# A change to a kernel

A Trainium2 kernel in raw Bass. Each change is traced through the code before it is run; then its result is given, and at the end why.

## The inputs

The reference program's inputs, by name, type and shape:

~~~text
x: float32 [32, 64, 512]
ctx_4096: float32 [32, 64, 512]
mask_1x1xSxS2_ff0: float32 [1, 1, 64, 64]
g_xattn: float32 [1]
g_ffn: float32 [1]
L0_xattn_Wq: float32 [4096, 512]
L0_xattn_Wk: float32 [1024, 512]
L0_xattn_Wv: float32 [1024, 512]
L0_xattn_Wo: float32 [512, 4096]
L0_xattn_q_norm_w: float32 [128]
L0_xattn_k_norm_w: float32 [128]
L0_ffn_gate_w: float32 [16, 512]
L0_ffn_w_gate_up: float32 [16, 256, 512]
L0_ffn_w_down: float32 [16, 512, 128]
L0_ffn_shared_w_gate_up: float32 [1024, 512]
L0_ffn_shared_w_down: float32 [512, 512]
~~~

## The kernel

This version passes the check below. Parts that the changes do not touch are left out, as marked.

~~~python
from contextlib import ExitStack
import concourse.bass as bass
from concourse import mybir
F32 = mybir.dt.float32
F32R = mybir.dt.float32r
BF16 = mybir.dt.bfloat16
I32 = mybir.dt.int32
U32 = mybir.dt.uint32
ALU = mybir.AluOpType
ACT = mybir.ActivationFunctionType
AX = mybir.AxisListType.X
P = 128
B, S, D = 32, 64, 512
T = B * S
KD = D // P
H, KVH, HD = 32, 8, 128
HG = H // KVH
NT = T // P
CT = 2 * P
NC = T // CT
CB = CT // S
STEPS = KVH * NC
E, EI = 16, 128
SI = 512
NB = (2 * T + E * (P - 1)) // P + 1
NBX = NB + 2
EPS = 1e-5
def build(nc, x, ctxT, wk, wv, w_att, w_shd, mask, g_x, g_f, q_w, k_w, gate, w_gu, w_dn, out):
    kbuf = nc.dram_tensor("kbuf", [STEPS, P, CT], F32, kind="Internal").ap()
    vbuf = nc.dram_tensor("vbuf", [STEPS, P, CT], F32, kind="Internal").ap()
    h2buf = nc.dram_tensor("h2buf", [T, D], F32, kind="Internal").ap()
    ybuf = nc.dram_tensor("ybuf", [NB * P, D], F32, kind="Internal").ap()
    slotbuf = nc.dram_tensor("slotbuf", [NB * P, 1], I32, kind="Internal").ap()
# ... lines 34 to 37 left out
    with ExitStack() as ctx:
        def sb(name, shape, dt=F32, stack=ctx):
            return stack.enter_context(nc.sbuf_tensor(name, shape, dt))
        def sem(name):
            return ctx.enter_context(nc.semaphore(name))
        ident = sb("ident", [P, P])
        mhalf = sb("mhalf", [P, 16])
        maskb = sb("maskb", [P, S])
# ... lines 46 to 61 left out
        with ExitStack() as a:
            W = [[sb(f"w{p}{'hl'[q]}", [P, 4096], F32R, a) for q in range(2)] for p in range(2)]
# ... lines 64 to 77 left out
            vo = sb("vo", [P, KVH * HD], F32, a)
            kn = sb("kn", [P, KVH, HD], F32, a)
            ko = sb("ko", [P, KVH, P], F32, a)
            ksq = sb("ksq", [P, 2, 4, HD], F32, a)
            kss = sb("kss", [P, KVH], F32, a)
            kv_ = sb("kv_", [P, KVH], F32, a)
            kr = sb("kr", [P, KVH], F32, a)
            xt = [sb(f"xt{q}", [P, D], F32, a) for q in range(2)]
            h1 = sb("h1", [P, D], F32, a)
            st1 = sb("st1", [P, 6], F32, a)
            mv1 = sb("mv1", [P, 2], F32, a)
            ve1 = sb("ve1", [P, 1], F32, a)
            rs1 = sb("rs1", [P, 1], F32, a)
        with ExitStack() as a:
            qs = sb("qs", [P, 2, CB, 2, S], F32, a)
            sq = sb("sq", [P, 2, CB, 2, S], F32, a)
            pb = sb("pb", [P, 8, S], F32, a)
            sqb = sb("sqb", [P, 3, 2, CB, 2, S], BF16, a)
            pt = [sb(f"pt{'hl'[q]}", [P, 4, P], F32R, a) for q in range(2)]
            ah = sb("ah", [P, 2, HG, 2, S], F32R, a)
            al = sb("al", [P, 2, HG, 2, S], F32R, a)
            kt = sb("kt", [P, CB, S], F32, a)
            vt = sb("vt", [P, 2, HD], F32, a)
            wraw = sb("wraw", [P, 512], F32, a)
            vhl = [sb(f"vt{'hl'[q]}", [P, 2, HD], F32R, a) for q in range(2)]
            onec = sb("onec", [P, 1], BF16, a)
            qv = sb("qv", [P, 8], F32, a)
            qr = sb("qr", [P, 8], F32, a)
            mx = sb("mx", [P, 8], F32, a)
            sm = sb("sm", [P, 8], F32, a)
            rc = sb("rc", [P, 8], F32, a)
        with ExitStack() as a:
            xt3 = [sb(f"xt3{q}", [P, D], F32, a) for q in range(2)]
            h2 = [sb(f"h2{q}", [P, D], F32, a) for q in range(4)]
            lgT = sb("lgT", [E, T], F32, a)
            draw = sb("draw", [P, 4 * D], F32, a)
            g_hi = sb("g_hi", [P, KD, P], F32R, a)
# ... lines 115 to 142 left out
        PS = [ctx.enter_context(nc.psum_tensor(f"ps{q}", [P, 512], F32)) for q in range(8)]
# ... lines 144 to 158 left out
        s_done, s_scaled, s_masked, s_max, s_sub, s_exp, s_sum, s_rcp, p_ready = (
            sem("s_done"), sem("s_scaled"), sem("s_masked"), sem("s_max"), sem("s_sub"), sem("s_exp"),
            sem("s_sum"), sem("s_rcp"), sem("p_ready"))
        sq_pool, sq_b1, sq_r, sq_b2, sq_b3, v_split, pT_hi = (
            sem("sq_pool"), sem("sq_b1"), sem("sq_r"), sem("sq_b2"), sem("sq_b3"), sem("v_split"), sem("pT_hi"))
        pT_done, pT_evac, pv_done, a_hi, a_lo, o_done, acc_done = (
            sem("pT_done"), sem("pT_evac"), sem("pv_done"), sem("a_hi"), sem("a_lo"), sem("o_done"),
            sem("acc_done"))
# ... lines 167 to 190 left out
        def _(sp):
            for s in (v_stored, k_stored, *y_st, *h2_stored):
                sp.sem_inc(s, 16)
            for j, g in enumerate((g_x, g_f)):
                sp.dma_start(gcol[:, j:j + 1], g.to_broadcast([P, 1])).then_inc(setup_in, 16)
            sp.dma_start(qkw[:, 0:1], q_w).then_inc(setup_in, 16)
            sp.dma_start(qkw[:, 1:2], k_w).then_inc(setup_in, 16)
# ... lines 198 to 200 left out
            for j in range(4):
                src = (wk, wv)[j // 2][:, (j % 2) * 2048:(j % 2 + 1) * 2048]
                sp.dma_start(accf[:, j * 2048:(j + 1) * 2048], src).then_inc(kvw_in[j], 16)
            sp.dma_start(xt[0][:], x[0]).then_inc(x_in, 16)
            for n in range(NT):
# ... lines 206 to 222 left out
                sp.dma_start(k_st[n // 2, n % 2], ko[:]).then_inc(k_stored, 16)
            sp.wait_ge(v_stored, 16 * NT + 16)
            sp.wait_ge(k_stored, 16 * NT + 16)
            sp.wait_ge(w_hi, 8)
            sp.wait_ge(w_lo, 8)
            sp.dma_start(kt[:].rearrange("p b t -> p (b t)"), kbuf[0]).then_inc(kt_in, 16)
            sp.dma_start(vt[:].rearrange("p b t -> p (b t)"), vbuf[0]).then_inc(vt_in, 16)
            sp.dma_start(wraw[:], w_att[NC]).then_inc(wr_in, 16)
            with sp.Fori(0, STEPS - 1) as i:
                sp.wait_ge(s_done, i + 1)
                sp.dma_start(kt[:].rearrange("p b t -> p (b t)"), kbuf[i + 1]).then_inc(kt_in, 16)
                sp.wait_ge(w_hi, i + 9)
                sp.wait_ge(w_lo, i + 9)
                sp.dma_start(wraw[:], w_att[i + 1 + NC]).then_inc(wr_in, 16)
                sp.wait_ge(v_split, 2 * i + 2)
                sp.dma_start(vt[:].rearrange("p b t -> p (b t)"), vbuf[i + 1]).then_inc(vt_in, 16)
            sp.wait_ge(s_done, STEPS)
            sp.dma_start(kt[:].rearrange("p b t -> p (b t)"), kbuf[0]).then_inc(kt_in, 16)
            sp.wait_ge(p_ready, STEPS + 1)
            sp.wait_ge(a_lo, 2 * STEPS)
            sp.wait_ge(o_done, 2 * STEPS)
            sp.wait_ge(w_lo, STEPS + 8)
            sp.dma_start(graw[:], gate).then_inc(g_in, 16)
            sp.dma_start(draw[:], w_shd).then_inc(shd_in, 16)
            sp.dma_start(slotbuf.rearrange("(p b) o -> p (b o)", p=P), zi[:]).then_inc(zero_st, 16)
            for n in range(NT):
                if n >= 1:
                    sp.wait_ge(x3_in, 16 * n)
                if n >= 2:
                    sp.wait_ge(x1_done, n - 1)
                sp.dma_start(xt3[n % 2][:], x[n]).then_inc(x3_in, 16)
            with sp.Fori(0, NT // 4) as m:
                for q in range(4):
                    sp.wait_ge(h2_done, 4 * m + q + 1)
                    sp.dma_start(h2_t[4 * m + q], h2[q][:]).then_inc(h2_stored[q], 16)
            for q in range(4):
                sp.wait_ge(h2_stored[q], 16 * (NT // 4) + 16)
            sp.wait_ge(shd_lo, 1)
            sp.wait_ge(slot_ok, 1)
            sp.dma_start(wdn[:], w_dn.rearrange("e p n -> p e n")).then_inc(wdn_in, 16)
            def load_gate_up(c):
                sp.wait_ge(gu_done, 8 * c + 8)
                sp.dma_start(wgu[:, bass.ds(4 * c, 4), :],
                             w_gu[bass.ds(4 * c, 4)].rearrange("e p n -> p e n")).then_inc(wgu_in, 16)
# ... lines 267 to 282 left out
        def _(pool):
            pool.memset(mhalf[:], -0.5).then_inc(pool_const, 1)
            pool.memset(ident[:], 0.0).then_inc(ident_ok, 1)
            pool.wait_ge(ident_ok, 1)
            pool.affine_select(out=ident[:], in_=ident[:], compare_op=ALU.not_equal, fill=1.0, base=0,
                               pattern=[[-1, P]], channel_multiplier=1).then_inc(ident_ok, 1)
            pool.memset(zi[:], 0).then_inc(pool_const, 1)
# ... lines 290 to 310 left out
            def split_squares(j):
                flat = lambda t: t.rearrange("p b h s -> p (b h s)")
                part = [flat(sqb[:, z, 0]) for z in range(3)]
                pool.wait_ge(q_sq, 2 * j + 1)
                pool.wait_ge(ss_done, j + 1)
                pool.sem_inc(pool_mark, 1)
                pool.tensor_copy(part[0], flat(sq[:, 0])).then_inc(sq_pool, 1)
                pool.wait_ge(sq_pool, 4 * j + 1)
                pool.tensor_tensor(flat(sq[:, 0]), flat(sq[:, 0]), part[0], ALU.subtract).then_inc(sq_pool, 1)
                pool.wait_ge(sq_pool, 4 * j + 2)
                pool.sem_inc(pool_mark, 1)
                pool.tensor_copy(part[1], flat(sq[:, 0])).then_inc(sq_pool, 1)
                pool.wait_ge(sq_pool, 4 * j + 3)
                pool.tensor_tensor(part[2], flat(sq[:, 0]), part[1], ALU.subtract).then_inc(sq_pool, 1)
            def inverse_root(j):
                pool.wait_ge(q_var, j + 1)
                pool.tensor_tensor(qr[:], qv[:], mhalf[:, 0:8], ALU.pow).then_inc(q_rt, 1)
            with pool.Fori(0, STEPS) as j:
                split_squares(j)
                pool.wait_ge(vt_in, 16 * j + 16)
# ... lines 331 to 333 left out
                pool.wait_ge(v_split, 2 * j + 1)
                pool.tensor_tensor(vhl[1][:], vt[:], vhl[0][:], ALU.subtract).then_inc(v_split, 1)
                inverse_root(j)
            split_squares(STEPS)
            inverse_root(STEPS)
            pool.wait_ge(var3, 1)
            pool.tensor_tensor(rs3[:], ve3[:], mhalf[:, 0:NT], ALU.pow).then_inc(rt3, 1)
# ... lines 341 to 348 left out
                pool.wait_ge(h2_stored[q], 16 * (NT // 4) + 16)
            pool.wait_ge(gu_done, 32)
            with pool.Fori(0, NBX // 2) as m:
                for q in range(2):
                    b = 2 * m + q
                    pool.wait_ge(xgT_done, b + 1)
                    pool.tensor_copy(icur[q][:], sidx[:, bass.ds(b, 1)]).then_inc(ic_ok, 1)
                    pool.wait_ge(ic_ok, b + 1)
                    pool.sem_inc(pool_mark, 1)
                    pool.indirect_dma_start(xg[q][:], None, h2buf,
                                            bass.IndirectOffsetOnAxis(icur[q][:, 0:1], 0)).then_inc(xg_in[q], 16)
            pool.wait_ge(y_st[0], 16 * (NB // 2) + 16)
            pool.wait_ge(y_st[1], 16 * (NB // 2) + 16)
            for n in range(NT):
                pool.wait_ge(add2, n + 1)
                for s, (y, y_in) in enumerate(((y1, y1_in), (y2, y2_in))):
                    pool.indirect_dma_start(y[n % 2][:], None, ybuf,
                                            bass.IndirectOffsetOnAxis(sli[:, s, n:n + 1], 0)).then_inc(y_in[n % 2], 16)
        def split_product(pe, dst, l_hi, l_lo, r_hi, r_lo, first, last):
            pe.matmul(dst, l_hi, r_lo, start=first, stop=False)
            pe.matmul(dst, l_lo, r_hi, start=False, stop=False)
            return pe.matmul(dst, l_hi, r_hi, start=False, stop=last)
        @block.tensor
        def _(pe):
            pe.wait_ge(ident_ok, 2)
            pe.sem_inc(xgT_done, 2)
            pe.sem_inc(ss_done, 1)
            pe.sem_inc(pv_done, 2)
            def kv_half(j, cp, tt):
                for k in range(KD):
                    w = slice((j % 2) * 2048 + k * 512, (j % 2) * 2048 + (k + 1) * 512)
                    ts = slice(tt * P, (tt + 1) * P)
                    mm = split_product(pe, PS[j][:], c_hi[cp][:, k, ts], c_lo[cp][:, k, ts],
                                       W[j // 2][0][:, w], W[j // 2][1][:, w], k == 0, k == KD - 1)
                return mm
            with pe.Fori(0, NC // 2) as m:
                for cp in range(2):
                    for tt in range(2):
# ... lines 387 to 396 left out
                        for k in range(KD):
                            mm = pe.transpose(PS[6][:, k * P:(k + 1) * P], h1[:, k * P:(k + 1) * P], ident[:])
                        mm.then_inc(hT_done, 1)
                        for j in range(2):
# ... lines 401 to 403 left out
                        for j in range(2):
                            pe.wait_ge(kn_done, 2 * n + 3 + j)
                            pe.wait_ge(kT_evac, 2 * n + 1 + j)
                            for q in range(4):
                                mm = pe.transpose(PS[4 + j][:, q * P:(q + 1) * P], kn[:, 4 * j + q, :], ident[:])
                            mm.then_inc(kT_done, 1)
            def q_head(hp, h, chunk, w):
                for k in range(KD):
                    c0 = k * 512 + (2 * hp + h) * P
                    hc = [hT[:, bass.ds(chunk, 1), x_, k, :].rearrange("p a t -> p (a t)") for x_ in range(2)]
                    mm = split_product(pe, PS[hp][:, h * CT:(h + 1) * CT], w[0][:, c0:c0 + P],
                                       w[1][:, c0:c0 + P], hc[0], hc[1], k == 0, k == KD - 1)
                return mm
            def scores(j):
                pe.wait_ge(q_copy, 2 * j + 2)
                pe.wait_ge(kt_in, 16 * j + 16)
                for hp in range(2):
                    for b in range(CB):
                        for h in range(2):
                            mm = pe.matmul(PS[3][h * S:(h + 1) * S, (CB * hp + b) * S:(CB * hp + b + 1) * S],
                                           qs[:, hp, b, h], kt[:, b, :], start=True, stop=True)
                mm.then_inc(s_done, 1)
            def q_sums(j):
                pe.wait_ge(sq_pool, 4 * j + 4)
                pe.wait_ge(sq_b1, j + 1)
                pe.wait_ge(sq_b2, j + 1)
                pe.wait_ge(sq_b3, j + 1)
                for hp in range(2):
                    for b in range(CB):
                        for z in range(3):
                            mm = pe.matmul(PS[2][:, CB * hp + b:CB * hp + b + 1],
                                           sqb[:, z, hp, b].rearrange("p h s -> p (h s)"), onec[:],
                                           start=(z == 0), stop=(z == 2))
                mm.then_inc(ss_done, 1)
            def project_out(i, bp, w_o, heads):
                if heads[0] == 0:
                    pe.wait_ge(acc_done, 2 * i + 1 + bp)
                for h in heads:
                    c0 = 2048 + h * 512
                    lh, ll = (t[:, bp, h].rearrange("p b s -> p (b s)") for t in (ah, al))
                    mm = split_product(pe, PS[6 + bp][:], lh, ll, w_o[0][:, c0:c0 + 512],
                                       w_o[1][:, c0:c0 + 512], h == 0, h == HG - 1)
                if heads[-1] == HG - 1:
                    mm.then_inc(o_done, 1)
            def step(i, chunk_q, w_q, w_o, q_ready, o_ready):
                if q_ready is not None:
                    pe.wait_ge(w_lo, q_ready)
                pe.wait_ge(q_sq, 2 * i + 1)
                q_head(0, 0, chunk_q, w_q)
                q_head(0, 1, chunk_q, w_q).then_inc(q_done, 1)
                pe.wait_ge(q_sq, 2 * i + 2)
                pe.wait_ge(sq_b1, i + 1)
                q_head(1, 0, chunk_q, w_q)
                pe.wait_ge(p_ready, i + 1)
                for m in range(4):
                    src = pb[:, CB * (m // 2) + 2 * (m % 2):CB * (m // 2) + 2 * (m % 2) + 2, :]
                    mm = pe.transpose(PS[2][:, m * P:(m + 1) * P], src.rearrange("p b s -> p (b s)"), ident[:])
                mm.then_inc(pT_done, 1)
                q_head(1, 1, chunk_q, w_q).then_inc(q_done, 1)
                pe.wait_ge(pT_hi, i + 1)
                pe.wait_ge(pT_evac, i + 1)
                pe.wait_ge(v_split, 2 * i + 2)
                for b2 in range(2):
                    rows = slice(b2 * S, (b2 + 1) * S)
                    for bp in range(2):
                        probs = [t[rows].rearrange("p (h b) q -> p b h q", b=2)[:, bp] for t in pt]
                        mm = split_product(pe, PS[4 + b2][:, bp * 256:(bp + 1) * 256], vhl[0][rows, bp, :],
                                           vhl[1][rows, bp, :], probs[0], probs[1], True, True)
                    mm.then_inc(pv_done, 1)
                scores(i + 1)
                pe.wait_ge(w_lo, o_ready)
                pe.wait_ge(a_hi, 2 * i + 2)
                pe.wait_ge(a_lo, 2 * i + 2)
                project_out(i, 0, w_o, (0, 1, 2))
                q_sums(i + 1)
                project_out(i, 0, w_o, (3,))
                project_out(i, 1, w_o, (0, 1, 2, 3))
            pe.wait_ge(w_lo, 4)
            for hp in range(2):
                q_head(hp, 0, 0, W[0])
                q_head(hp, 1, 0, W[0]).then_inc(q_done, 1)
            scores(0)
            pe.wait_ge(acc_zero, 1)
            q_sums(0)
            with pe.Fori(0, KVH // 2) as gg:
                for p in range(2):
                    i0 = 2 * NC * gg + NC * p
                    with pe.Fori(0, NC - 1) as t:
                        step(i0 + t, t + 1, W[p], W[p], None, i0 + 8)
                    step(i0 + NC - 1, 0, W[1 - p], W[p], i0 + 12, i0 + 8)
            with pe.Fori(0, NT // 4) as m:
                for q in range(4):
                    pe.wait_ge(h2_done, 4 * m + q + 1)
                    for k in range(KD):
                        mm = pe.transpose(PS[q][:, k * P:(k + 1) * P], h2[q][:, k * P:(k + 1) * P], ident[:])
                    mm.then_inc(h2T_done, 1)
            pe.wait_ge(h2T_hi, NT)
# ... lines 501 to 509 left out
            for n in range(NT):
                mm = pe.transpose(PS[0][:, n * E:(n + 1) * E], lgT[:, n * P:(n + 1) * P], ident[0:E, 0:E])
            mm.then_inc(lgt_done, 1)
            pe.wait_ge(rank_in, 1)
# ... lines 514 to 517 left out
            def gate_up(c, it):
                pe.wait_ge(act_f, 4 * c + it + 1)
                for u in range(2):
                    for k in range(KD):
                        c0 = k * 2 * SI + u * SI + it * P
                        mm = split_product(pe, PS[2 * (it % 2) + u][:], W[0][0][:, c0:c0 + P],
                                           W[0][1][:, c0:c0 + P], hT[:, bass.ds(2 * c, 2), 0, k, :],
                                           hT[:, bass.ds(2 * c, 2), 1, k, :], k == 0, k == KD - 1)
                    mm.then_inc(gu_done, 1)
            def down(c, it):
                pe.wait_ge(act_lo, 4 * c + it + 1)
                for tl in range(4):
                    if it == 0:
                        pe.wait_ge(sh_done, 4 * c + tl + 1)
                    c0 = it * 512
                    mm = split_product(pe, PS[4 + tl][:], W[1][1][:, c0 + tl * P:c0 + (tl + 1) * P],
                                       W[1][1][:, 2048 + c0 + tl * P:2048 + c0 + (tl + 1) * P],
                                       W[1][0][:, c0:c0 + 512], W[1][0][:, 2048 + c0:2048 + c0 + 512],
                                       it == 0, it == 3)
                    if it == 3:
                        mm.then_inc(dn_done, 1)
            def shared(c):
                for it in range(3):
                    gate_up(c, it)
                down(c, 0)
                gate_up(c, 3)
                for it in range(1, 4):
                    down(c, it)
# ... lines 546 to 549 left out
            pe.wait_ge(sh_done, 16)
            pe.transpose(PS[7][:, 0:NB], srowf[:], ident[0:NB, 0:NB]).then_inc(srowT, 1)
            pe.wait_ge(sidx_ok, 1)
            shared(3)
            def expert_T(b, q):
                pe.wait_ge(xg_in[q], 8 * (b - q) + 16)
                for k in range(KD):
                    mm = pe.transpose(PS[q][:, k * P:(k + 1) * P], xg[q][:, k * P:(k + 1) * P], ident[:])
                mm.then_inc(xgT_done, 1)
            def expert_gate_up(b, q):
                e = pe.value_load(ebi[0:1, bass.ds(b, 1)], min_val=0, max_val=E - 1)
                pe.wait_ge(xgT_evac, b + 1)
                for k in range(KD):
                    mm = pe.matmul(PS[2 + q][:, 0:2 * EI], xgT[q][:, k, :],
                                   wgu[:, bass.ds(e, 1), k * 2 * EI:(k + 1) * 2 * EI].rearrange("p a n -> p (a n)"),
                                   start=(k == 0), stop=(k == KD - 1))
                mm.then_inc(eg_done, 1)
            def expert_down(b, q):
                e = pe.value_load(ebi[0:1, bass.ds(b, 1)], min_val=0, max_val=E - 1)
                pe.wait_ge(eT_evac, b + 1)
                pe.wait_ge(ye_ok, b + 1)
                pe.matmul(PS[5 + q][:], acteT[:], wdn[:, bass.ds(e, 1), :].rearrange("p a n -> p (a n)"),
                          start=True, stop=True).then_inc(ed_done, 1)
# ... lines 573 to 578 left out
            with pe.Fori(0, NB // 2) as m:
                for q in range(2):
                    b = 2 * m + q
                    expert_T(b + 2, q)
                    pe.wait_ge(e_act, b + 1)
                    pe.transpose(PS[4][:, 0:P], acte[:], ident[:]).then_inc(eT_done, 1)
                    expert_gate_up(b + 1, 1 - q)
                    expert_down(b, q)
        @block.scalar
        def _(act):
# ... lines 589 to 592 left out
            act.wait_ge(ctx_in, 16)
            act.copy(c_hi[0][:], craw[:]).then_inc(ctx_hi, 1)
            for j in range(4):
                act.wait_ge(kvw_in[j], 16)
                act.copy(W[j // 2][0][:, (j % 2) * 2048:(j % 2 + 1) * 2048],
                         accf[:, j * 2048:(j + 1) * 2048]).then_inc(kvw_hi, 1)
            act.wait_ge(const_dve, 1)
            with act.Fori(0, NC // 2) as m:
                for cp in range(2):
                    for tt in range(2):
                        c = 2 * m + cp
                        n = 4 * m + 2 * cp + tt
                        if tt == 1:
                            act.wait_ge(ctx_in, 16 * c + 32)
                            act.copy(c_hi[1 - cp][:], craw[:]).then_inc(ctx_hi, 1)
                        for j in range(2):
                            act.wait_ge(k_done, 2 * n + 1 + j)
                            act.activation(ksq[:, j].rearrange("p g d -> p (g d)"), PS[j][:],
                                           ACT.Square).then_inc(k_sq, 1)
                        act.wait_ge(hT_done, n + 1)
                        act.copy(hT[:, bass.ds(c, 1), 0, :, tt * P:(tt + 1) * P].rearrange("p a k t -> p (a k) t"),
                                 PS[6][:].rearrange("p (k t) -> p k t", k=KD)).then_inc(hT_hi, 1)
                        act.wait_ge(v_stored, 16 * n + 16)
                        for j in range(2):
                            act.wait_ge(v_done, 2 * n + 1 + j)
                            act.copy(vo[:, j * 512:(j + 1) * 512], PS[2 + j][:]).then_inc(v_evac, 1)
                        act.wait_ge(k_stored, 16 * n + 16)
                        for j in range(2):
# ... lines 621 to 623 left out
            act.wait_ge(w0_in, 16)
            for s in range(8):
                act.copy(W[0][0][:, s * 512:(s + 1) * 512], accf[:, s * 512:(s + 1) * 512]).then_inc(w_hi, 1)
            act.wait_ge(v_stored, 16 * NT + 16)
            act.wait_ge(k_stored, 16 * NT + 16)
            act.wait_ge(w_lo, 8)
            q_view = lambda hp: PS[hp][:].rearrange("p (h b s) -> p b h s", h=2, b=CB)
            def q_out(hp, j):
                act.wait_ge(q_done, 2 * j + 1 + hp)
                act.copy(qs[:, hp], q_view(hp)).then_inc(q_copy, 1)
                act.wait_ge(ss_done, j + 1)
                act.activation(sq[:, hp], q_view(hp), ACT.Square).then_inc(q_sq, 1)
            def squares_1(j):
                act.activation(sqb[:, 0, 1], q_view(1), ACT.Square).then_inc(sq_b1, 1)
            def squares_2(j):
                act.wait_ge(sq_r, j + 1)
                act.copy(sqb[:, 1, 1], sq[:, 1]).then_inc(sq_b2, 1)
            def exps(j):
                act.wait_ge(s_sub, j + 1)
                act.activation(pb[:], pb[:], ACT.Exp).then_inc(s_exp, 1)
            q_out(0, 0)
            q_out(1, 0)
            squares_1(0)
            squares_2(0)
            exps(0)
            def act_step(i, w, sl):
                act.wait_ge(wr_in, 16 * i + 16)
                act.copy(w[0][:, bass.ds(sl * 512, 512)] if not isinstance(sl, int) else
                         w[0][:, sl * 512:(sl + 1) * 512], wraw[:]).then_inc(w_hi, 1)
                act.wait_ge(s_done, i + 1)
                q_out(0, i + 1)
                act.wait_ge(pT_done, i + 1)
                act.copy(pt[0][:].rearrange("p m q -> p (m q)"), PS[2][:]).then_inc(pT_hi, 1)
                q_out(1, i + 1)
                for b2 in range(2):
                    act.wait_ge(pv_done, 2 * i + 3 + b2)
                    act.copy(ah[:].rearrange("p a h b s -> p (a h) b s")[:, :, b2, :],
                             PS[4 + b2][:].rearrange("p (h s) -> p h s", s=S)).then_inc(a_hi, 1)
                squares_1(i + 1)
                squares_2(i + 1)
                exps(i + 1)
            with act.Fori(0, KVH // 2) as gg:
                for p in range(2):
                    i0 = 2 * NC * gg + NC * p
                    with act.Fori(0, NC - 1) as t:
                        act_step(i0 + t, W[1 - p], t)
                    act_step(i0 + NC - 1, W[1 - p], NC - 1)
            act.wait_ge(o_done, 2 * STEPS)
            act.wait_ge(shd_in, 16)
            act.copy(W[1][0][:, 0:2048], draw[:]).then_inc(shd_hi, 1)
            act.wait_ge(g_in, 16)
            act.wait_ge(const_dve, 4)
            act.copy(g_hi[:, :, 0:E], graw[:].rearrange("p (k e) -> p k e", k=KD)).then_inc(g_hi_ok, 1)
            with act.Fori(0, NT // 4) as m:
                for q in range(4):
                    act.wait_ge(h2T_done, 4 * m + q + 1)
                    act.copy(hT[:, bass.ds(2 * m + q // 2, 1), 0, :, (q % 2) * P:(q % 2 + 1) * P].rearrange(
                        "p a k t -> p (a k) t"), PS[q][:].rearrange("p (k t) -> p k t", k=KD)).then_inc(h2T_hi, 1)
            for c in range(4):
                act.wait_ge(lg_done, c + 1)
                act.copy(lgT[:, c * 512:(c + 1) * 512], PS[4 + c][0:E, :]).then_inc(lg_evac, 1)
            act.wait_ge(rt_sub, 1)
            act.activation(rb[:], ra[:], ACT.Exp).then_inc(rt_exp, 1)
            def silu_split(c):
                for it in range(4):
                    act.wait_ge(gu_done, 8 * c + 2 * it + 1)
                    act.wait_ge(act_f, 4 * c + it + 2)
                    act.activation(sgt[0][:], PS[2 * (it % 2)][:], ACT.Silu).then_inc(sil, 1)
                    act.wait_ge(act_f, 4 * c + it + 3)
                    act.copy(W[1][1][:, it * 512:(it + 1) * 512], aft[0][:]).then_inc(act_hi, 1)
            with act.Fori(0, 4) as c:
                silu_split(c)
            def xT_out(b, q):
                act.wait_ge(xgT_done, b + 3)
                act.copy(xgT[q][:].rearrange("p k t -> p (k t)"), PS[q][:]).then_inc(xgT_evac, 1)
            def silu(b, q):
                act.wait_ge(eg_done, b + 1)
                act.activation(sge[:], PS[2 + q][:, 0:EI], ACT.Silu).then_inc(e_sil, 1)
# ... lines 702 to 712 left out
        def _(dve):
# ... lines 714 to 719 left out
            dve.wait_ge(setup_in, 96)
            dve.tensor_tensor(wqk[:], qkw[:, 0:1], qkw[:, 1:2], ALU.mult).then_inc(const_dve, 1)
            dve.wait_ge(ctx_hi, 1)
            dve.tensor_tensor(c_lo[0][:], craw[:], c_hi[0][:], ALU.subtract).then_inc(ctx_lo, 1)
            for j in range(4):
                dve.wait_ge(kvw_hi, j + 1)
                cs = slice((j % 2) * 2048, (j % 2 + 1) * 2048)
                dve.tensor_tensor(W[j // 2][1][:, cs], accf[:, j * 2048:(j + 1) * 2048],
                                  W[j // 2][0][:, cs], ALU.subtract).then_inc(kvw_lo, 1)
            with dve.Fori(0, NC // 2) as m:
                for cp in range(2):
                    for tt in range(2):
# ... lines 732 to 740 left out
                        if tt == 1:
                            dve.wait_ge(ctx_hi, c + 2)
                            dve.tensor_tensor(c_lo[1 - cp][:], craw[:], c_hi[1 - cp][:],
                                              ALU.subtract).then_inc(ctx_lo, 1)
                        dve.wait_ge(ln_rt, n + 1)
                        dve.tensor_scalar(h1[:], xt[tt][:], mv1[:, 0:1], rs1[:, 0:1], ALU.subtract,
                                          ALU.mult).then_inc(h_done, 1)
                        dve.wait_ge(k_sq, 2 * n + 2)
                        dve.tensor_reduce(kss[:], ksq[:].rearrange("p j g d -> p (j g) d"), AX,
                                          ALU.add).then_inc(k_ss, 1)
                        dve.wait_ge(k_ss, n + 1)
                        dve.tensor_scalar(kv_[:], kss[:], 1.0 / HD, EPS, ALU.mult, ALU.add).then_inc(k_var, 1)
                        dve.wait_ge(hT_hi, n + 1)
                        ts = slice(tt * P, (tt + 1) * P)
                        dve.tensor_tensor(hT[:, bass.ds(c, 1), 1, :, ts].rearrange("p a k t -> p (a k) t"),
                                          PS[6][:].rearrange("p (k t) -> p k t", k=KD),
                                          hT[:, bass.ds(c, 1), 0, :, ts].rearrange("p a k t -> p (a k) t"),
                                          ALU.subtract).then_inc(hT_lo, 1)
                        dve.wait_ge(k_rt, n + 1)
                        for j in range(2):
                            dve.tensor_tensor(kn[:, 4 * j:4 * j + 4, :],
                                              PS[j][:].rearrange("p (g d) -> p g d", d=HD),
                                              kr[:, 4 * j:4 * j + 4].unsqueeze(2).to_broadcast([P, 4, HD]),
                                              ALU.mult).then_inc(kn_done, 1)
            for s in range(8):
                dve.wait_ge(w_hi, s + 1)
                cs = slice(s * 512, (s + 1) * 512)
                dve.tensor_tensor(W[0][1][:, cs], accf[:, cs], W[0][0][:, cs], ALU.subtract).then_inc(w_lo, 1)
            def split_squares(j):
                dve.wait_ge(sq_b1, j + 1)
                dve.wait_ge(q_sq, 2 * j + 2)
                dve.tensor_tensor(sq[:, 1], sq[:, 1], sqb[:, 0, 1], ALU.subtract).then_inc(sq_r, 1)
                dve.wait_ge(sq_r, j + 1)
                dve.wait_ge(sq_b2, j + 1)
                dve.tensor_tensor(sqb[:, 2, 1], sq[:, 1], sqb[:, 1, 1], ALU.subtract).then_inc(sq_b3, 1)
            def add_out(i, bp, tile):
                dve.wait_ge(o_done, 2 * i + 1 + bp)
                dst = accf[:, bass.ds((tile + bp) * D, D)] if not isinstance(tile, int) else \
                    accf[:, (tile + bp) * D:(tile + bp + 1) * D]
                dve.tensor_tensor(dst, PS[6 + bp][:], dst, ALU.add).then_inc(acc_done, 1)
            def softmax(j, *meanwhile):
                per_row = lambda t: t[:].unsqueeze(2).to_broadcast([P, 8, S])
                dve.wait_ge(ss_done, j + 2)
                dve.tensor_scalar(qv[:], PS[2][:, 0:8], HD * EPS, None, ALU.add).then_inc(q_var, 1)
                if meanwhile:
                    meanwhile[0]()
                dve.wait_ge(q_rt, j + 1)
                dve.wait_ge(s_done, j + 1)
                dve.tensor_tensor(pb[:], PS[3][:].rearrange("p (b s) -> p b s", s=S), per_row(qr),
                                  ALU.mult).then_inc(s_scaled, 1)
                dve.wait_ge(s_scaled, j + 1)
                dve.tensor_tensor(pb[:], pb[:], maskb[:].unsqueeze(1).to_broadcast([P, 8, S]),
                                  ALU.add).then_inc(s_masked, 1)
                dve.wait_ge(s_masked, j + 1)
                dve.tensor_reduce(mx[:], pb[:], AX, ALU.max).then_inc(s_max, 1)
                dve.wait_ge(s_max, j + 1)
                dve.tensor_tensor(pb[:], pb[:], per_row(mx), ALU.subtract).then_inc(s_sub, 1)
                if meanwhile:
                    meanwhile[1]()
                dve.wait_ge(s_exp, j + 1)
                dve.tensor_reduce(sm[:], pb[:], AX, ALU.add).then_inc(s_sum, 1)
                dve.wait_ge(s_sum, j + 1)
                dve.reciprocal(rc[:], sm[:]).then_inc(s_rcp, 1)
                dve.wait_ge(s_rcp, j + 1)
                dve.tensor_tensor(pb[:], pb[:], per_row(rc), ALU.mult).then_inc(p_ready, 1)
            def dve_step(i, w, sl, tile):
                dve.wait_ge(w_hi, i + 9)
                ws = bass.ds(sl * 512, 512) if not isinstance(sl, int) else slice(sl * 512, (sl + 1) * 512)
                dve.tensor_tensor(w[1][:, ws], wraw[:], w[0][:, ws], ALU.subtract).then_inc(w_lo, 1)
                dve.wait_ge(pT_hi, i + 1)
                dve.tensor_tensor(pt[1][:].rearrange("p m q -> p (m q)"), PS[2][:],
                                  pt[0][:].rearrange("p m q -> p (m q)"), ALU.subtract).then_inc(pT_evac, 1)
                for b2 in range(2):
                    dve.wait_ge(a_hi, 2 * i + 1 + b2)
                    dve.tensor_tensor(al[:].rearrange("p a h b s -> p (a h) b s")[:, :, b2, :],
                                      PS[4 + b2][:].rearrange("p (h s) -> p h s", s=S),
                                      ah[:].rearrange("p a h b s -> p (a h) b s")[:, :, b2, :],
                                      ALU.subtract).then_inc(a_lo, 1)
                split_squares(i + 1)
                softmax(i + 1, lambda: add_out(i, 0, tile), lambda: add_out(i, 1, tile))
            dve.wait_ge(v_stored, 16 * NT + 16)
            dve.wait_ge(k_stored, 16 * NT + 16)
            dve.wait_ge(acc_zero, 2)
            split_squares(0)
            softmax(0)
            with dve.Fori(0, KVH // 2) as gg:
                for p in range(2):
                    i0 = 2 * NC * gg + NC * p
                    with dve.Fori(0, NC - 1) as t:
                        dve_step(i0 + t, W[1 - p], t, 2 * t)
                    dve_step(i0 + NC - 1, W[1 - p], NC - 1, 2 * NC - 2)
            dve.wait_ge(const_act, 1)
            dve.wait_ge(acc_done, 2 * STEPS + 2)
            for n in range(NT):
                dve.wait_ge(x3_in, 16 * n + 16)
                dve.scalar_tensor_tensor(out=acc[:, n, :], in0=acc[:, n, :], scalar=tg[:, 0:1], in1=xt3[n % 2][:],
                                         op0=ALU.mult, op1=ALU.add).then_inc(x1_done, 1)
                dve.wait_ge(x1_done, n + 1)
                dve.bn_stats(st3[:, n, :], acc[:, n, :]).then_inc(st_done, 1)
# ... lines 840 to 846 left out
            dve.wait_ge(shd_hi, 1)
            dve.tensor_tensor(W[1][0][:, 2048:4096], draw[:], W[1][0][:, 0:2048], ALU.subtract).then_inc(shd_lo, 1)
            dve.wait_ge(g_hi_ok, 1)
            dve.wait_ge(const_dve, 4)
            dve.tensor_tensor(g_lo[:, :, 0:E], graw[:].rearrange("p (k e) -> p k e", k=KD), g_hi[:, :, 0:E],
                              ALU.subtract).then_inc(g_lo_ok, 1)
            dve.wait_ge(rt3, 1)
            with dve.Fori(0, NT // 4) as m:
                for q in range(4):
                    n = 4 * m + q
                    dve.wait_ge(h2_stored[q], 16 * m + 16)
                    dve.tensor_scalar(h2[q][:], acc[:, bass.ds(n, 1), :].rearrange("p a d -> p (a d)"),
                                      mv3[:, bass.ds(n, 1), 0], rs3[:, bass.ds(n, 1)], ALU.subtract,
                                      ALU.mult).then_inc(h2_done, 1)
                for q in range(4):
                    n = 4 * m + q
# ... lines 863 to 865 left out
                    dve.tensor_tensor(part[1], PS[q][:].rearrange("p (k t) -> p k t", k=KD), part[0],
                                      ALU.subtract).then_inc(h2T_lo, 1)
            links = [0]
            def link(ins):
                links[0] += 1
                ins.then_inc(rt_dve, 1)
                dve.wait_ge(rt_dve, links[0])
# ... lines 873 to 876 left out
            link(dve.tensor_reduce(rsm[:], logits, AX, ALU.max))
            dve.tensor_tensor(ra[:], logits, over_e(rsm[:]), ALU.subtract).then_inc(rt_sub, 1)
            dve.wait_ge(rt_exp, 1)
            link(dve.tensor_reduce(rsm[:], rb[:], AX, ALU.add))
# ... lines 881 to 921 left out
            def shared(c):
                for it in range(4):
                    dve.wait_ge(sil, 4 * c + it + 1)
                    dve.wait_ge(gu_done, 8 * c + 2 * it + 2)
                    if it >= 1:
                        dve.wait_ge(act_lo, 4 * c + it)
                    dve.tensor_tensor(aft[0][:], PS[2 * (it % 2) + 1][:], sgt[0][:], ALU.mult).then_inc(act_f, 1)
                    dve.wait_ge(act_f, 4 * c + it + 3)
                    dve.wait_ge(act_hi, 4 * c + it + 1)
                    dve.tensor_tensor(W[1][1][:, 2048 + it * 512:2048 + (it + 1) * 512], aft[0][:],
                                      W[1][1][:, it * 512:(it + 1) * 512], ALU.subtract).then_inc(act_lo, 1)
                for tl in range(4):
                    dve.wait_ge(dn_done, 4 * c + tl + 1)
                    n = 4 * c + tl
                    dst = accf[:, n * D:(n + 1) * D] if isinstance(n, int) else accf[:, bass.ds(n * D, D)]
                    dve.scalar_tensor_tensor(out=dst, in0=PS[4 + tl][:], scalar=tg[:, 1:2], in1=dst,
                                             op0=ALU.mult, op1=ALU.add).then_inc(sh_done, 1)
            with dve.Fori(0, 3) as c:
                shared(c)
# ... lines 941 to 945 left out
            def gated(b, q):
                dve.wait_ge(e_sil, b + 1)
                dve.tensor_tensor(acte[:], PS[2 + q][:, EI:2 * EI], sge[:], ALU.mult).then_inc(e_act, 1)
            gated(0, 0)
            with dve.Fori(0, NB // 2) as m:
# ... lines 951 to 958 left out
            with dve.Fori(0, NT // 2) as m:
                for q in range(2):
# ... lines 961 to 963 left out
                    dve.scalar_tensor_tensor(out=row, in0=y1[q][:], scalar=cw[:, 0, bass.ds(n, 1)], in1=row,
                                             op0=ALU.mult, op1=ALU.add).then_inc(add1, 1)
                    dve.wait_ge(add1, n + 1)
                    dve.wait_ge(y2_in[q], 16 * m + 16)
                    dve.scalar_tensor_tensor(out=row, in0=y2[q][:], scalar=cw[:, 1, bass.ds(n, 1)], in1=row,
                                             op0=ALU.mult, op1=ALU.add).then_inc(add2, 1)
def kernel(**inputs):
    import numpy as np
# ... lines 972 to 974 left out
    pt = np.ascontiguousarray
    def by_k(w):
        return w.reshape(w.shape[0], KD, P).transpose(2, 1, 0)
    def halves(w):
        return pt(by_k(w).reshape(P, KD, 2, 512).transpose(0, 2, 1, 3).reshape(P, 4096))
# ... lines 980 to 1001 left out
    aps = {k: nc.dram_tensor(f"in_{k}", v.shape, mybir.dt.from_np(v.dtype), kind="ExternalInput").ap()
           for k, v in arrays.items()}
    out = nc.dram_tensor("out_0", (NT, P, D), F32, kind="ExternalOutput").ap()
# ... lines 1005 to 1008 left out
~~~

## The check

Each version is built for the chip and then run in the instruction-level simulator with its race detector on. The run must end, and the outputs must be finite and agree with the reference within bounds. A version can fail by a data race, a semaphore race, a deadlock, NaN or inf, wrong values, a read of memory that it has not written, or a refusal by the build. The simulator fills memory that was never written with NaN and refuses most reads of bytes that still belong to an earlier tile.

## Change 1, to the kernel above

~~~diff
--- before.py
+++ after.py
@@ -1,4 +1,5 @@
 from contextlib import ExitStack
+import numpy as np
 import concourse.bass as bass
 from concourse import mybir
 F32 = mybir.dt.float32
@@ -238,8 +239,8 @@
                 sp.dma_start(vt[:].rearrange("p b t -> p (b t)"), vbuf[i + 1]).then_inc(vt_in, 16)
             sp.wait_ge(s_done, STEPS)
             sp.dma_start(kt[:].rearrange("p b t -> p (b t)"), kbuf[0]).then_inc(kt_in, 16)
-            sp.wait_ge(p_ready, STEPS + 1)
-            sp.wait_ge(a_lo, 2 * STEPS)
+            sp.wait_ge(p_ready, 2 * STEPS + 2)
+            sp.wait_ge(a_lo, 3 * STEPS)
             sp.wait_ge(o_done, 2 * STEPS)
             sp.wait_ge(w_lo, STEPS + 8)
             sp.dma_start(graw[:], gate).then_inc(g_in, 16)
@@ -364,6 +365,13 @@
                 for s, (y, y_in) in enumerate(((y1, y1_in), (y2, y2_in))):
                     pool.indirect_dma_start(y[n % 2][:], None, ybuf,
                                             bass.IndirectOffsetOnAxis(sli[:, s, n:n + 1], 0)).then_inc(y_in[n % 2], 16)
+        A_PARTS = ((0, slice(0, 2)), (1, slice(0, 1)), (1, slice(1, 2)))
+        def a_view(t, b2, tiles):
+            return t[:, tiles, :, b2, :].rearrange("p a h s -> p (a h) s")
+        def pv_view(b2, tiles):
+            return PS[4 + b2][:, tiles.start * 256:tiles.stop * 256].rearrange("p (h s) -> p h s", s=S)
+        def pT_view(t, bp):
+            return t.rearrange("p (h b) q -> p b h q", b=2)[:, bp]
         def split_product(pe, dst, l_hi, l_lo, r_hi, r_lo, first, last):
             pe.matmul(dst, l_hi, r_lo, start=first, stop=False)
             pe.matmul(dst, l_lo, r_hi, start=False, stop=False)
@@ -454,29 +462,33 @@
                 pe.wait_ge(q_sq, 2 * i + 2)
                 pe.wait_ge(sq_b1, i + 1)
                 q_head(1, 0, chunk_q, w_q)
-                pe.wait_ge(p_ready, i + 1)
                 for m in range(4):
+                    if m % 2 == 0:
+                        pe.wait_ge(p_ready, 2 * i + 1 + m // 2)
                     src = pb[:, CB * (m // 2) + 2 * (m % 2):CB * (m // 2) + 2 * (m % 2) + 2, :]
                     mm = pe.transpose(PS[2][:, m * P:(m + 1) * P], src.rearrange("p b s -> p (b s)"), ident[:])
                 mm.then_inc(pT_done, 1)
                 q_head(1, 1, chunk_q, w_q).then_inc(q_done, 1)
-                pe.wait_ge(pT_hi, i + 1)
-                pe.wait_ge(pT_evac, i + 1)
                 pe.wait_ge(v_split, 2 * i + 2)
                 for b2 in range(2):
                     rows = slice(b2 * S, (b2 + 1) * S)
                     for bp in range(2):
-                        probs = [t[rows].rearrange("p (h b) q -> p b h q", b=2)[:, bp] for t in pt]
+                        if b2 == 0:
+                            pe.wait_ge(pT_hi, 2 * i + 1 + bp)
+                            pe.wait_ge(pT_evac, 2 * i + 1 + bp)
+                        probs = [pT_view(t[rows], bp) for t in pt]
                         mm = split_product(pe, PS[4 + b2][:, bp * 256:(bp + 1) * 256], vhl[0][rows, bp, :],
                                            vhl[1][rows, bp, :], probs[0], probs[1], True, True)
                     mm.then_inc(pv_done, 1)
                 scores(i + 1)
                 pe.wait_ge(w_lo, o_ready)
-                pe.wait_ge(a_hi, 2 * i + 2)
-                pe.wait_ge(a_lo, 2 * i + 2)
+                pe.wait_ge(a_hi, 3 * i + 2)
+                pe.wait_ge(a_lo, 3 * i + 2)
                 project_out(i, 0, w_o, (0, 1, 2))
                 q_sums(i + 1)
                 project_out(i, 0, w_o, (3,))
+                pe.wait_ge(a_hi, 3 * i + 3)
+                pe.wait_ge(a_lo, 3 * i + 3)
                 project_out(i, 1, w_o, (0, 1, 2, 3))
             pe.wait_ge(w_lo, 4)
             for hp in range(2):
@@ -639,8 +651,10 @@
                 act.wait_ge(sq_r, j + 1)
                 act.copy(sqb[:, 1, 1], sq[:, 1]).then_inc(sq_b2, 1)
             def exps(j):
-                act.wait_ge(s_sub, j + 1)
-                act.activation(pb[:], pb[:], ACT.Exp).then_inc(s_exp, 1)
+                for hp in range(2):
+                    act.wait_ge(s_sub, 2 * j + 1 + hp)
+                    act.activation(pb[:, CB * hp:CB * hp + CB, :], pb[:, CB * hp:CB * hp + CB, :], ACT.Exp).then_inc(
+                        s_exp, 1)
             q_out(0, 0)
             q_out(1, 0)
             squares_1(0)
@@ -653,12 +667,13 @@
                 act.wait_ge(s_done, i + 1)
                 q_out(0, i + 1)
                 act.wait_ge(pT_done, i + 1)
-                act.copy(pt[0][:].rearrange("p m q -> p (m q)"), PS[2][:]).then_inc(pT_hi, 1)
+                for bp in range(2):
+                    act.copy(pT_view(pt[0][:], bp), pT_view(PS[2][:].rearrange("p (m q) -> p m q", m=4), bp)).then_inc(
+                        pT_hi, 1)
                 q_out(1, i + 1)
-                for b2 in range(2):
+                for b2, tiles in A_PARTS:
                     act.wait_ge(pv_done, 2 * i + 3 + b2)
-                    act.copy(ah[:].rearrange("p a h b s -> p (a h) b s")[:, :, b2, :],
-                             PS[4 + b2][:].rearrange("p (h s) -> p h s", s=S)).then_inc(a_hi, 1)
+                    act.copy(a_view(ah, b2, tiles), pv_view(b2, tiles)).then_inc(a_hi, 1)
                 squares_1(i + 1)
                 squares_2(i + 1)
                 exps(i + 1)
@@ -782,6 +797,8 @@
                 per_row = lambda t: t[:].unsqueeze(2).to_broadcast([P, 8, S])
                 dve.wait_ge(ss_done, j + 2)
                 dve.tensor_scalar(qv[:], PS[2][:, 0:8], HD * EPS, None, ALU.add).then_inc(q_var, 1)
+                half = lambda t, hp: t[:, CB * hp:CB * hp + CB, :]
+                half_row = lambda t, hp: t[:, CB * hp:CB * hp + CB].unsqueeze(2).to_broadcast([P, CB, S])
                 if meanwhile:
                     meanwhile[0]()
                 dve.wait_ge(q_rt, j + 1)
@@ -794,27 +811,28 @@
                 dve.wait_ge(s_masked, j + 1)
                 dve.tensor_reduce(mx[:], pb[:], AX, ALU.max).then_inc(s_max, 1)
                 dve.wait_ge(s_max, j + 1)
-                dve.tensor_tensor(pb[:], pb[:], per_row(mx), ALU.subtract).then_inc(s_sub, 1)
+                for hp in range(2):
+                    dve.tensor_tensor(half(pb, hp), half(pb, hp), half_row(mx, hp), ALU.subtract).then_inc(s_sub, 1)
                 if meanwhile:
                     meanwhile[1]()
-                dve.wait_ge(s_exp, j + 1)
+                dve.wait_ge(s_exp, 2 * j + 2)
                 dve.tensor_reduce(sm[:], pb[:], AX, ALU.add).then_inc(s_sum, 1)
                 dve.wait_ge(s_sum, j + 1)
                 dve.reciprocal(rc[:], sm[:]).then_inc(s_rcp, 1)
                 dve.wait_ge(s_rcp, j + 1)
-                dve.tensor_tensor(pb[:], pb[:], per_row(rc), ALU.mult).then_inc(p_ready, 1)
+                for hp in range(2):
+                    dve.tensor_tensor(half(pb, hp), half(pb, hp), half_row(rc, hp), ALU.mult).then_inc(p_ready, 1)
             def dve_step(i, w, sl, tile):
                 dve.wait_ge(w_hi, i + 9)
                 ws = bass.ds(sl * 512, 512) if not isinstance(sl, int) else slice(sl * 512, (sl + 1) * 512)
                 dve.tensor_tensor(w[1][:, ws], wraw[:], w[0][:, ws], ALU.subtract).then_inc(w_lo, 1)
-                dve.wait_ge(pT_hi, i + 1)
-                dve.tensor_tensor(pt[1][:].rearrange("p m q -> p (m q)"), PS[2][:],
-                                  pt[0][:].rearrange("p m q -> p (m q)"), ALU.subtract).then_inc(pT_evac, 1)
-                for b2 in range(2):
-                    dve.wait_ge(a_hi, 2 * i + 1 + b2)
-                    dve.tensor_tensor(al[:].rearrange("p a h b s -> p (a h) b s")[:, :, b2, :],
-                                      PS[4 + b2][:].rearrange("p (h s) -> p h s", s=S),
-                                      ah[:].rearrange("p a h b s -> p (a h) b s")[:, :, b2, :],
+                for bp in range(2):
+                    dve.wait_ge(pT_hi, 2 * i + 1 + bp)
+                    dve.tensor_tensor(pT_view(pt[1][:], bp), pT_view(PS[2][:].rearrange("p (m q) -> p m q", m=4), bp),
+                                      pT_view(pt[0][:], bp), ALU.subtract).then_inc(pT_evac, 1)
+                for z, (b2, tiles) in enumerate(A_PARTS):
+                    dve.wait_ge(a_hi, 3 * i + 1 + z)
+                    dve.tensor_tensor(a_view(al, b2, tiles), pv_view(b2, tiles), a_view(ah, b2, tiles),
                                       ALU.subtract).then_inc(a_lo, 1)
                 split_squares(i + 1)
                 softmax(i + 1, lambda: add_out(i, 0, tile), lambda: add_out(i, 1, tile))
~~~

### Trace

1. The hunks, in the diff's order.
 - A top-level `import numpy as np`.
 - SP final waits: `p_ready` 2*STEPS+2, `a_lo` 3*STEPS.
 - Helpers `A_PARTS`, `a_view`, `pv_view` (PS[4], PS[5]) and `pT_view`.
 - PE `step`: `p_ready` waited per pair of transposes into PS[2]; `pT_hi`/`pT_evac` waited per `bp`; `a_hi`/`a_lo` waited at 3i+2 and 3i+3.
 - ACT: `exps` in two halves of `pb`; PS[2] copied in two parts; PS[4]/PS[5] copied in three parts.
 - DVE: the max subtraction and final multiply in halves; the `pt[1]` residual in two parts reading PS[2]; the `al` residual in three parts reading PS[4]/PS[5].

2. Names and shapes. `np` is also imported inside `kernel`, so the new import changes no printed operand. With `CB=4`, `half(pb, 0)` is blocks 0:4 and `half(pb, 1)` is 4:8; `half_row` gives [P,4,S]. `pT_view` on [P,4,P] takes m = 2h+bp, so bp 0 is m = 0, 2 and bp 1 is m = 1, 3. `a_view` merges a stride of 512 elements with four heads of stride 128, which is regular. `pv_view(1, slice(1, 2))` is columns 256:512, four heads of 64. Outputs are F32R or F32 in SBUF, at most one input of each DVE instruction lies in PSUM, and no Pool operand changes. No new tile is allocated.

3. Are the softmax halves ordered? Trip j=0: DVE raises `s_sub` to 1 and 2; ACT waits 1, then 2, and raises `s_exp` to 1 and 2; DVE waits `s_exp` 2 before the sum. Trip j=1: ACT waits 3 and 4, DVE waits 4. Last, j=64 (STEPS = 8*8 = 64): waits 129 and 130, and 130. While ACT exponentiates half 0, DVE writes half 1 only. `mx` is read by both subtractions, and both finish before `s_exp` reaches 2j+2. The sum, reciprocal and multiplies remain linked by `s_sum` and `s_rcp`.

4. Can PE transpose unfinished probabilities? At i=0, m=0 waits `p_ready` 1 and reads blocks 0:2; m=1 reads 2:4. m=2 waits 2 and reads 4:8 with m=3. At i=1 the waits are 3 and 4; at i=63, 127 and 128. The final softmax raises the total to 130, which equals SP's 2*64+2. PE writes PS[2] while DVE multiplies SBUF data; DVE's earlier read of PS[2] for `qv` is closed through `q_var`, Pool, `q_rt` and the later chain. The next overwrite of `pb` follows a `pT_hi` wait, which implies `pT_done`.

5. Does PV read missing halves of `pt`? b2=0, bp=0 waits 2i+1 on both semaphores and reads m=0, 2; bp=1 waits 2i+2 and reads m=1, 3. For i=0 these are 1 and 2, for i=63 127 and 128. b2=1 comes after both. Each split product starts a finished column group, so the bit clearing in a bank loses no open sum. `q_sums(i + 1)` overwrites PS[2] only after both readers reached 2i+2.

6. Does the output projection read missing parts? `A_PARTS` gives z=0: b2 0, both tiles; z=1: b2 1, tile 0; z=2: b2 1, tile 1. `project_out(i, 0, ...)` needs z=0 and z=1, hence 3i+2. `project_out(i, 1, ...)` needs z=2, hence 3i+3. At i=0 the values are 2 and 3, at i=63 191 and 192 = 3*STEPS. The next PV writes follow those waits. The next writes of `ah` follow `pv_done` from matmuls issued after the projection; the Trainium skill's TensorE page says matmuls complete in program order.

7. Can the new waits close a cycle? ACT needs `pT_done` for its PS[2] parts, and `pv_done` at 2i+3 and 2i+4 for the three others (the initial increment is 2). Neither depends on a projection. DVE's third residual needs only `a_hi` 3i+3. ACT then runs squares; PE reaches `q_sums(i + 1)` after three heads of projection 0, and DVE's `add_out` comes later. No cycle appears.

8. Who reads PS[2] when it is evacuated in parts? ACT issues `pT_view(PS[2]...)` for bp=0, increments `pT_hi` to 2i+1, and issues bp=1 with no wait between. DVE waits only `pT_hi, 2 * i + 1 + bp`, so for i=0 value 1 admits its bp=0 read of PS[2]. At that moment ACT's bp=1 copy, 256 elements on all partitions of the same bank, is next in its queue or running. ACT waits on no DVE semaphore there, and DVE does not wait for 2. The columns differ (m=0, 2 against m=1, 3), but all lie in the 2 KiB of PS[2].

9. Do different columns or read-only access close it? The Trainium skill's PSUM page says two engines on one bank and quadrant at once raise `PSUM_COLLISION`, reads against reads included and disjoint columns included. The removed code copied the entire bank before DVE's `pT_hi` wait passed, so its two readers were ordered. No remaining line orders ACT's bp=1 read with DVE's bp=0 read.

10. PS[5] has the same pattern. After z=1, `a_hi` is 3i+2 and DVE reads columns 0:256 of PS[5]. ACT's z=2 copy waits only `pv_done, 2 * i + 4`, already met, and reads columns 256:512. The removed code used one whole bank per `a_hi` increment, so DVE on PS[4] met ACT on PS[5], different banks. PS[4] stays whole and is clean.

11. Lines around the changed blocks that are left out could hold waits on the rescaled semaphores; the printed lines show none with an old count. Counts, views and data dependences close. The unclosed fault is the ACT/DVE overlap in PS[2], first met in step i=0 and repeated each step, with PS[5] second. The order leaves it open on every schedule, and the queues make overlap nearly immediate. The remaining doubt is whether the check counts a pair of reads as a bank conflict. The forecast is a PSUM bank conflict.

Verdict before the run: it fails with a data race (chance of passing: 36 in 100).

### Result

The version failed with a data race.

~~~text
PsumBankConflict: PSUM bank conflict (core 0): DVE READ(ps2) and the earlier Activation READ(ps2) both use PSUM bank 2, partitions 0-31, and nothing orders them: the earlier instruction is Activation instruction #147 and engine DVE is only synchronized with Activation instructions through #146.
Prior Instruction I-3041 : ACT TensorCopy out=[dt.float32r@pth_set+128:[[512, 128], [256, 2], [1, 128]]] in=[dt.float32@ps2_set+128:[[512, 128], [256, 2], [1, 128]]]  update:S[pT_hi]++1
Current Instruction I-3664 : DVE TensorTensor wait:S[pT_hi]>=R[DVE_tmp_3661] out=[dt.float32r@ptl_set:[[512, 128], [256, 2], [1, 128]]] in=[dt.float32@ps2_set:[[512, 128], [256, 2], [1, 128]], dt.float32r@pth_set:[[512, 128], [256, 2], [1, 128]]] op=AluOpType.subtract  update:S[pT_evac]++1
~~~

## Trying a fix

Steps 8 and 9 found this: in PS[2], Activation #147 is the bp=1 copy at `ps2_set+128`, and DVE's bp=0 read is synchronized only through #146. DVE must wait for both copies, `pT_hi` at 2i+2. Step 10's PS[5] pair likewise needs `a_hi` at 3i+3 for z=1.

~~~diff
--- before.py
+++ after.py
@@ -827,10 +827,10 @@
                 ws = bass.ds(sl * 512, 512) if not isinstance(sl, int) else slice(sl * 512, (sl + 1) * 512)
                 dve.tensor_tensor(w[1][:, ws], wraw[:], w[0][:, ws], ALU.subtract).then_inc(w_lo, 1)
+                dve.wait_ge(pT_hi, 2 * i + 2)
                 for bp in range(2):
-                    dve.wait_ge(pT_hi, 2 * i + 1 + bp)
                     dve.tensor_tensor(pT_view(pt[1][:], bp), pT_view(PS[2][:].rearrange("p (m q) -> p m q", m=4), bp),
                                       pT_view(pt[0][:], bp), ALU.subtract).then_inc(pT_evac, 1)
-                for z, (b2, tiles) in enumerate(A_PARTS):
-                    dve.wait_ge(a_hi, 3 * i + 1 + z)
+                for b2, tiles in A_PARTS:
+                    dve.wait_ge(a_hi, 3 * i + 1 + 2 * b2)
                     dve.tensor_tensor(a_view(al, b2, tiles), pv_view(b2, tiles), a_view(ah, b2, tiles),
                                       ALU.subtract).then_inc(a_lo, 1)
~~~

DVE now enters PS[2] after both ACT copies and PS[5] after both ACT parts; on PS[4], `a_hi` 3i+1 still covers its only copy. Every increment count stays, so the PE and SP waits keep matching. ACT's copies wait only for `pT_done` and `pv_done`, never for these DVE reads, so no cycle arises. The halves of `pb` are disjoint and linked. The remaining risk is a fault hidden behind the first, perhaps in a left-out line. Chance of passing: 88 in 100.

The patched version passed the check.

The run confirms the guards on `PS[2]` and `PS[5]` together, not on a chip; no run tested the `PS[5]` one alone. The patch cures the overlap and gives up DVE's first residual beside ACT's second copy in both banks. The forecast's "never for these DVE reads" is false: `pv_done` follows PE's `pT_evac` waits, so those copies follow DVE's `PS[2]` reads. No cycle results, since DVE's `PS[2]` reads of step i need from ACT only `w_hi` and `pT_hi`, which ACT raises before it waits for that step's `pv_done`.

## Why change 1 failed

The deciding rule is on the Trainium skill's PSUM page: two engines may not access one bank × quadrant at once, reads against reads and disjoint columns included. In the kernel before the change, one whole-bank copy preceded the only increment. A chip would be harmed when the reads overlap: the page reports `PSUM_COLLISION`, status 1004 and mostly wrong data for colliding readers.

The trace in hindsight. The forecast was right, and by the reported cause. Step 10's second overlap, in `PS[5]`, is real in the code, but no message showed it; the patched version orders it as well.

Two side statements are too wide. Step 3: "DVE writes half 1 only"; from softmax(1) on, `meanwhile[1]()` also writes `accf` before DVE waits for `s_exp`. Step 7: "Neither depends on a projection"; on PE's in-order queue `pT_done` and `pv_done` of step i≥1 follow the projections of step i-1; the projections of step i come after them. Neither changes the verdict.

The first result settles step 11's doubt: the check does count two reads as a conflict. Its remark on left-out waits is answered by the patched version, which keeps the rescaled counts and passes.

To carry over. When a PSUM evacuation shared by ACT and DVE is split with a semaphore increment per part, check whether the first increment lets one engine read a bank × quadrant that the other is still reading; disjoint columns or read-only access do not make that safe.
